# Transformer layer: graph mixing, banded attention, top-two expert feed-forward

A Trainium2 kernel in raw Bass, and a series of changes to it. Each change is traced through the code, then its result is given.

The first block runs 32 graphs of 128 tokens through embedding, graph mixing, banded attention and routing, as a software pipeline of steps `c` in groups of four on five engine queues. `sp` moves score rows through `dram["shear"]` to cut out the band, and meanwhile rewrites the experts' up-projection weights, split into high and low parts, into `dram["w_up"]`. The expert block then takes row tiles in expert order, splits and transposes them, multiplies by `w_in` and `w_out`, and adds the weighted rows to `out` with an indirect DMA. `w_in_all` lies over `qkv_split` (experts 0 to 2) and `room` (experts 3 to 7, 3840 columns each), so `load_up` may write a slice only after the attention buffers under it are finished. Within a block, ordering between the queues comes from hand-placed semaphore counts.

## The inputs

The reference program's inputs, by name, type and shape:

~~~text
x: int32 [32, 128]
mask_BS_i1_0: int32 [32, 128]
fside_BSS_graph: float32 [32, 128, 128]
L0_tok_tok_emb: float32 [30522, 192]
L0_tok_seg_emb: float32 [2, 192]
L0_tok_pos_emb: float32 [128, 192]
L0_tok_dense_w: float32 [192, 192]
L0_tok_dense_b: float32 [192]
L0_tok_ln_gamma: float32 [192]
L0_tok_ln_beta: float32 [192]
L0_attn_Wq: float32 [192, 768]
L0_attn_bq: float32 [768]
L0_attn_Wk: float32 [192, 768]
L0_attn_bk: float32 [768]
L0_attn_Wv: float32 [192, 768]
L0_attn_bv: float32 [768]
L0_attn_Wo: float32 [768, 192]
L0_attn_bo: float32 [192]
L0_ffn_Wr: float32 [8, 192]
L0_ffn_Wi: float32 [8, 768, 192]
L0_ffn_bi: float32 [8, 768]
L0_ffn_Wo: float32 [8, 192, 768]
L0_ffn_bo: float32 [8, 192]
~~~

## The kernel

This version passes the check below. Parts that the changes do not touch are left out, as marked.

~~~python
import concourse.bass as bass
from concourse import mybir
from contextlib import ExitStack
f32 = mybir.dt.float32
f32r = mybir.dt.float32r
bf16 = mybir.dt.bfloat16
i32 = mybir.dt.int32
u32 = mybir.dt.uint32
ALU = mybir.AluOpType
ACT = mybir.ActivationFunctionType
AX = mybir.AxisListType
P = 128
B, S, D = 32, 128, 192
DC = D // 2
NH, HD = 12, 64
A = NH * HD
HALF = 32
BAND = 2 * HALF + 1
G = 4
NG = B // G
SLOT = HALF + S
PITCH = NH * SLOT
HEAD_PAIRS = ((0, 4), (4, 6))
NE, F = 8, 768
FC = F // P
T = B * S
REGION = T + P
LOAD_AT = (31, 32, 33, 34, 35, 35, 36, 36)
ROW = D + 2
NOWHERE = NE * REGION
TILES = (2 * T + NE * (P - 1)) // P
NO_TOKEN = 2 * T
STEPS = T // P
EARLY, CONSTANTS = 6, 24
KC = 5
ROOM = (NE - 3) * KC * F
TERMS = ((0, 0), (1, 1), (2, 2), (0, 3), (3, 4))
def wait_apart(eng, passed, sem, value):
    if not isinstance(value, int):
        value = eng.to_reg(value)
        eng.wait_ge(passed, 1)
    if not isinstance(value, int) or value > 0:
        eng.wait_ge(sem, value)
def exists(m):
    return not isinstance(m, int) or 0 <= m < B
def wait_count(eng, sem, value):
    if not isinstance(value, int) or value > 0:
        eng.wait_ge(sem, value)
def attention_block(nc, dram, shared):
# ... lines 50 to 53 left out
    with ctx:
        def sb(name, shape, dt=f32):
            return ctx.enter_context(nc.sbuf_tensor(name, shape, dt))
        def sem(name):
            return ctx.enter_context(nc.semaphore(name))
        w_split = {m: qkv_split[:, i] for i, m in enumerate("qkv")}
        taken = [0]
        def part(a, b):
            at = taken[0]
            taken[0] += a * b
            return room[:, at:at + a * b].rearrange("p (a b) -> p a b", b=b)
        w_o = sb("w_o", [P, A // P, D])
# ... lines 66 to 89 left out
        seg_part = [sb(f"seg_part{k}", [P, D]) for k in range(2)]
        seg_pos = [sb(f"seg_pos{k}", [P, D]) for k in range(2)]
        emb = [sb(f"emb{k}", [P, D]) for k in range(2)]
        aggT = sb("aggT", [DC + 1, 2, S])
        h0 = sb("h0", [P, D])
        h_stats = sb("h_stats", [P, 6])
        h_mv = sb("h_mv", [P, 2])
        h_ve = sb("h_ve", [P, 1])
        h_rstd = sb("h_rstd", [P, 1])
        hn = sb("hn", [P, D])
        hg = sb("hg", [P, D])
        h1 = [sb(f"h1_{k}", [P, D]) for k in range(2)]
        stats1 = sb("stats1", [P, 6])
        mv1 = sb("mv1", [P, 2])
        ve1 = sb("ve1", [P, 1])
        rstd1 = sb("rstd1", [P, 1])
        x_full = sb("x_full", [P, D])
        x_cat = [sb(f"x_cat{k}", [P, 4, P]) for k in range(2)]
        h_res = sb("h_res", [P, B, D])
        xT = sb("xT", [P, 4, G * S], f32r)
        qT, kT = part(A // P, G * S), part(A // P, G * S)
        v = part(G, A)
        score = [part(NH, S) for k in range(2)]
        prob = [part(NH, S) for k in range(4)]
        up_raw = part(1, F)[:, 0, :]
        assert taken[0] <= ROOM
        zeros = prob[3][:].rearrange("p (o h) s -> p o (h s)", o=2)[:, 0, :]
        bias_row = {m: s_[:].rearrange("p (o h) s -> p o (h s)", o=2)[:, o, :]
                    for m, s_, o in (("q", score[0], 0), ("k", score[0], 1), ("v", score[1], 0))}
        band_max = sb("band_max", [P, NH])
        band_max0 = [sb(f"band_max0_{k}", [P, NH]) for k in range(2)]
        e_zero = [sb(f"e_zero{k}", [P, NH]) for k in range(2)]
        band_sum = sb("band_sum", [P, NH])
        denom = sb("denom", [P, NH])
        r_denom = sb("r_denom", [P, NH])
        p_zero = sb("p_zero", [P, NH])
        probT = sb("probT", [P, NH, S])
        oT = sb("oT", [P, A // P, S])
        h2 = [sb(f"h2_{k}", [P, D]) for k in range(2)]
        stats2 = sb("stats2", [P, 6])
        mv2 = sb("mv2", [P, 2])
        ve2 = sb("ve2", [P, 1])
        rstd2 = sb("rstd2", [P, 1])
        row_a = [sb(f"row_a{k}", [P, ROW]) for k in range(2)]
        row_b = [sb(f"row_b{k}", [P, ROW]) for k in range(2)]
        x2T = sb("x2T", [DC, 2, S])
        logits = sb("logits", [P, NE])
# ... lines 137 to 158 left out
        owner = sb("owner", [P, TILES])
        passed, jumps = (probT[:, h:h + NH // 2, :].rearrange("p h s -> p (h s)")[:, 0:TILES * NE].rearrange(
            "p (t e) -> p t e", e=NE) for h in (0, NH // 2))
        offset = sb("offset", [P, TILES])
        row_f = sb("row_f", [P, TILES])
        ps_s = ctx.enter_context(nc.psum_tensor("ps_s", [P, 1024], f32))
        ps_probT = [ctx.enter_context(nc.psum_tensor(f"ps_probT{i}", [P, 512], f32)) for i in range(2)]
        ps_o = ctx.enter_context(nc.psum_tensor("ps_o", [P, 1024], f32))
        ps_a = ctx.enter_context(nc.psum_tensor("ps_a", [P, 512], f32))
        ps_x = ctx.enter_context(nc.psum_tensor("ps_x", [P, 512], f32))
# ... lines 169 to 270 left out
        def _(sp):
# ... lines 272 to 287 left out
            for m, raw in (("q", qT), ("k", kT), ("v", v)):
                w, flat = dram["w" + m], raw[:].rearrange("p a b -> p (a b)")
                sp.dma_start(flat[:, 0:A], w[0:P]).then_inc(w_in[m], 16)
                sp.dma_start(flat[0:64, A:2 * A], w[P:D]).then_inc(w_in[m], 16)
                sp.dma_start(flat[64:P, A:2 * A], w[0:64]).then_inc(w_in[m], 16)
                sp.dma_start(flat[:, 2 * A:3 * A], w[64:D]).then_inc(w_in[m], 16)
                for p in (64, 96):
                    sp.dma_start(bias_row[m][p:p + 1, :], dram["b" + m].rearrange("(o n) -> o n", o=1)).then_inc(w_in[m], 16)
            sp.dma_start(w_router[:], dram["router"].rearrange("(c p) e -> p c e", p=DC)).then_inc(const_in, 16)
            sp.dma_start(w_o[:], dram["wo"].rearrange("(c p) e -> p c e", p=P)).then_inc(const_in, 16)
            sp.wait_ge(setup_pool, CONSTANTS)
            sp.dma_start(shear[0:P * PITCH].rearrange("(n h m) -> n h m", h=NH, m=SLOT)[:, :, 0:HALF],
                         prob[0][:, :, 0:HALF]).then_inc(pad_zero, 16)
            sp.dma_start(shear[P * PITCH:P * PITCH + HALF].rearrange("(o m) -> o m", o=1),
                         prob[0][0:1, 0, 0:HALF]).then_inc(pad_zero, 16)
            sp.dma_start(dram["w_up"][:, 4, 64:P, :].rearrange("e p f -> p e f"),
                         zeros[0:64].unsqueeze(1).broadcast_to([64, NE, F])).then_inc(zeros_out, 16)
            sp.wait_ge(pad_zero, 32)
            def store_h2(m, k):
                wait_apart(sp, setup_pool, h2_done, 3 * m + 1)
                sp.dma_start(out[bass.ds(m * S, S), :], h2[k % 2][:]).then_inc(out_free[k % 2], 16)
            def shift(c, k):
                wait_apart(sp, setup_pool, score_ev, 2 * c + 2)
                sp.dma_start(shear[0:P * PITCH].rearrange("(n h m) -> n h m", h=NH, m=SLOT)[:, :, HALF:SLOT],
                             score[k % 2][:]).then_inc(shear_out, 16)
                wait_apart(sp, setup_pool, shear_out, 16 * c + 16)
                wait_apart(sp, setup_pool, probT_mm, 3 * c - 9)
                if isinstance(c, int) and c == 3:
                    sp.wait_ge(zeros_out, 16)
                sp.dma_start(prob[k][:, :, 0:BAND],
                             bass.AP(shear.tensor, 0, [[PITCH + 1, P], [SLOT, NH], [1, BAND]])).then_inc(band_in, 16)
            def load_raw(e, c):
                value = 176 * e + 64 * c
                if not isinstance(value, int) or value > 0:
                    wait_apart(sp, setup_pool, split_out, value)
                sp.dma_start(up_raw[0:DC], dram["wi"][bass.ds(e, 1), c * DC:(c + 1) * DC, :].rearrange("o p f -> (o p) f")
                             ).then_inc(raw_in, 16)
                if c:
                    sp.dma_start(up_raw[DC:DC + 1], dram["bi"][bass.ds(e, 1), :]).then_inc(raw_in, 16)
            def store_split(e, c):
                wait_apart(sp, setup_pool, raw_lo_done, 2 * e + c + 1)
                hi, lo = up_hi, up_raw
                if c == 0:
                    parts = ((hi, 0, 96, 0, 0), (hi, 0, 64, 1, 64), (hi, 64, 96, 2, 0), (lo, 0, 96, 3, 0))
                else:
                    parts = ((hi, 0, 32, 0, 96), (hi, 32, 96, 1, 0), (hi, 0, 96, 2, 32), (lo, 0, 32, 3, 96),
                             (lo, 32, 96, 4, 0), (hi, 96, 97, 4, 64), (lo, 96, 97, 4, 96))
                for src, r0, r1, chunk, at in parts:
                    sp.dma_start(dram["w_up"][bass.ds(e, 1), chunk, at:at + r1 - r0, :].rearrange("o p f -> (o p) f"),
                                 src[r0:r1].bitcast(f32)).then_inc(split_out, 16)
            def load_up(e):
                if e < 2:
                    for m in range(2):
                        sp.wait_ge(qk_mm[m], 6 * NG)
                elif e == 2:
                    for m in range(2):
                        sp.wait_ge(v_mm[m], B)
                elif e == 3:
                    sp.wait_ge(score_mm, 2 * B)
                elif e == 4:
                    sp.wait_ge(oT_mm, 2 * B)
                    sp.wait_ge(probT_mm, 3 * B)
                elif e == NE - 1:
                    sp.wait_ge(split_out, 176 * NE)
                sp.dma_start(w_in_all[:, e].bitcast(f32), dram["w_up"][e].rearrange("c p f -> p c f")
                             ).then_inc(w_in_done, 16)
            def group(g):
                n = 4 * g
                if exists(n + 4):
                    for k in range(G):
                        wait_apart(sp, setup_pool, agg_mm, n + k + 1)
                        load_graph(n + 4 + k, k)
                for k in range(G):
                    c = n + k
                    if exists(c - 4):
                        store_h2(c - 4, k)
                    if exists(c - 1):
                        wait_apart(sp, setup_pool, band_in, 16 * c)
                    if exists(c - 2) and k % 2 == 0:
                        store_split(*((g, 0) if k else (g - 1, 1)))
                    if exists(c):
                        shift(c, k)
                    if exists(c) and k % 2 == 0:
                        load_raw(g, k // 2)
                    if isinstance(g, int):
                        for e in range(NE):
                            if LOAD_AT[e] == c:
                                load_up(e)
            group(0)
            group(1)
            with sp.Fori(2, NG - 1) as g:
                group(g)
            group(NG - 1)
            group(NG)
            group(NG + 1)
            sp.wait_ge(split_out, 176 * NE)
            sp.wait_ge(w_in_done, 16 * NE)
            for k in range(2):
                sp.wait_ge(out_free[k], 16 * (B // 2 + 1))
        @block.gpsimd
        def _(pool):
            setup = [0]
            def made(ins):
                setup[0] += 1
                ins.then_inc(setup_pool, 1)
                pool.wait_ge(setup_pool, setup[0])
            made(pool.memset(ids[:, B:B + G], 0))
            pool.wait_ge(ids_in, 32)
            pool.tensor_copy(ids4[:], ids[:, 0:G]).then_inc(staged, 1)
            pool.wait_ge(staged, 1)
            def gather(k):
                pool.indirect_dma_start(tok[k][:], None, dram["tok_emb"],
                                        bass.IndirectOffsetOnAxis(ap=ids4[:, k:k + 1], axis=0)).then_inc(tok_in[k], 16)
            for k in range(G):
                gather(k)
            made(pool.memset(seg_i[:, B:B + G], 0))
            made(pool.tensor_copy(seg_f[:], seg_i[:]))
            pool.tensor_copy(seg4[:], seg_f[:, 0:G]).then_inc(staged, 1)
# ... lines 406 to 408 left out
            made(pool.tensor_tensor(seg_diff[:], seg_diff[:], seg0[:], ALU.subtract))
            assert setup[0] == EARLY
            def embed(a, k):
                wait_apart(pool, setup_pool, agg_mm, a - 1)
# ... lines 413 to 430 left out
            def keep(a, k):
                wait_apart(pool, setup_pool, h1_done, 2 * a + 2)
                pool.tensor_tensor(h_res[:, bass.ds(a, 1), :].rearrange("p o d -> p (o d)"), h1[k % 2][:],
                                   attn_bo[:], ALU.add).then_inc(kept, 1)
            def rstd1_(a):
                rstd(h1_stat, 2 * a + 2, mv1, ve1, rstd1, 1e-5, h1_rstd, a)
            def low_part(a, k):
                wait_apart(pool, setup_pool, x_done, 3 * a + 3)
                flat = x_cat[k % 2][:].rearrange("p c s -> p (c s)")
                pool.tensor_tensor(flat[:, D:2 * D], x_full[:], flat[:, 0:D], ALU.subtract).then_inc(x_lo, 1)
            def stage_seg(g):
                wait_apart(pool, setup_pool, seg_done, 4 * g + 4)
                pool.tensor_copy(seg4[:], seg_f[:, bass.ds(4 * g + 4, G)]).then_inc(staged, 1)
                wait_apart(pool, setup_pool, staged, 2 * g + 4)
            def stage_ids(g):
                pool.tensor_copy(ids4[:], ids[:, bass.ds(4 * g + 8, G)]).then_inc(staged, 1)
                wait_apart(pool, setup_pool, staged, 2 * g + 5)
            def subtract_max(n, k):
                wait_apart(pool, setup_pool, max_done, 2 * n + 2)
                band = prob[k][:, :, 0:BAND]
                pool.tensor_tensor(band, band, all_heads(band_max0[k % 2]), ALU.subtract).then_inc(sub_done, 1)
            def low_raw(e, c):
# ... lines 453 to 457 left out
            def scatter(n, k):
                wait_apart(pool, setup_pool, placed, 9 * n + 9)
                pool.tensor_copy(row_a[k % 2][:, D + 1:D + 2], token_no[:, bass.ds(n, 1)]).then_inc(row_done, 1)
                wait_apart(pool, setup_pool, rowb_x, n + 1)
                pool.tensor_copy(row_b[k % 2][:, D + 1:D + 2], token_no[:, bass.ds(n, 1)]).then_inc(row_done, 1)
                wait_apart(pool, setup_pool, row_done, 2 * n + 2)
                for row, free, c in ((row_a, rowa_free, 0), (row_b, rowb_free, 1)):
# ... lines 465 to 522 left out
            def group(g):
                n = 4 * g
                a = n + 4
                more = exists(a)
                if more:
                    stage_seg(g)
                for k in range(G):
                    c = n + k
                    first = (0, 1, 3, 3)[k]
                    if exists(c - 1):
                        subtract_max(c - 1, (k + 3) % G)
                    if more and k == 0:
                        embed(a, 0)
                    if more and k:
                        low_part(a + (0, 0, 1, 3)[k], (0, 0, 1, 3)[k])
                    if more and k == 2:
                        affine(a + 2, 2)
                    if exists(c - 5):
                        scatter(c - 5, (k + 3) % G)
                    if more and k < 2:
                        embed(a + k + 1, k + 1)
                        rstd0(a + k)
                        affine(a + k, k)
                    if more and k == 2:
                        rstd1_(a + 2)
                        rstd0(a + 3)
                    if exists(c - 3):
                        rstd2_(c - 3)
                    if more and k == 0:
                        rstd1_(a)
                        keep(a, 0)
                    if more and k == 1:
                        rstd0(a + 2)
                        rstd1_(a + 1)
                        keep(a + 1, 1)
                        embed(a + 3, 3)
                    if more and k == 2:
                        affine(a + 3, 3)
                        keep(a + 2, 2)
                        low_part(a + 2, 2)
                        rstd1_(a + 3)
                        keep(a + 3, 3)
                    if more and k == 3:
                        stage_ids(g)
                        for j in range(G):
                            gather(j)
                    if exists(n) and k in (1, 3):
                        low_raw(g, k // 2)
# ... lines 571 to 583 left out
        def _(act):
# ... lines 585 to 596 left out
            def high(m, raw):
                act.wait_ge(w_in[m], 16 * 6)
                act.activation(w_split[m][:, 0:3, :].rearrange("p c n -> p (c n)"),
                               raw[:].rearrange("p a b -> p (a b)")[:, 0:3 * A], ACT.Copy).then_inc(w_hi, 1)
# ... lines 601 to 611 left out
            def scores(n, k, units=(0, 1)):
                if 0 in units:
                    wait_count(act, shear_out, 16 * n - 16)
                by_bank = score[k % 2][:].rearrange("p (i o) s -> p o i s", o=2)
                for u in units:
                    i0, i1 = HEAD_PAIRS[u]
                    act.wait_ge(score_mm, 2 * n + u + 1)
                    act.activation(by_bank[:, :, i0:i1, :], ps_score[:, :, 0:i1 - i0, :], ACT.Copy).then_inc(score_ev, 1)
            def exps(n, k):
# ... lines 621 to 625 left out
            def prob_t(n, k, u):
                act.wait_ge(probT_mm, 3 * n + u + 1)
                act.activation(probT[:, 4 * u:4 * u + 4, :], ps_probT[(3 * k + u) % 2][:].rearrange("p (h s) -> p h s", s=S),
                               ACT.Copy).then_inc(probT2_ev, 1)
            def fill(n, k):
                act.wait_ge(norm_done, 5 * n + 4)
                act.activation(prob[k][:, :, BAND:S], all_heads(p_zero, S - BAND), ACT.Copy).then_inc(fill_done, 1)
            def high_raw(e, c):
                act.wait_ge(raw_in, 48 * e + (16, 48)[c])
                act.activation(up_hi[0:DC + c], up_raw[0:DC + c], ACT.Copy).then_inc(raw_hi_done, 1)
            def copy_row(n, k):
                act.wait_ge(x2_done, n + 1)
                act.wait_ge(rowb_free[k % 2], 8 * (n - k) + 16 * (k // 2) + 16)
                act.activation(row_b[k % 2][:, 0:D], row_a[k % 2][:, 0:D], ACT.Copy).then_inc(rowb_x, 1)
            def o_t(n, half):
                act.wait_ge(oT_mm, 2 * n + half + 1)
                c0, c1 = ((0, 4), (4, 6))[half]
                act.activation(oT[:, c0:c1, :], ps_oT[:, c0:c1, :], ACT.Copy).then_inc(oT_ev, 1)
            def x2_t(n):
                act.wait_ge(x2T_mm, n + 1)
# ... lines 646 to 668 left out
            def group(g):
                n = 4 * g
                a = n + 4
                more = exists(a)
                for k in range(G):
                    c = n + k
                    first = (0, 1, 3, 3)[k]
                    k1, k2, k3 = (k + 3) % G, (k + 2) % G, (k + 1) % G
                    if more and k == 0:
                        act.wait_ge(staged, 2 * g + 4)
                        segment(a, 0)
                    if more and k < 3:
                        segment(a + k + 1, k + 1)
                    if exists(c):
                        scores(c, k, (0,))
                    if exists(c - 3):
                        prob_t(c - 3, k3, 1)
                    if exists(c):
                        v_low(c, k)
                    if exists(n) and k in (1, 3):
                        high_raw(g, k // 2)
                    if exists(c - 4):
                        x2_t(c - 4)
                    if exists(c):
                        scores(c, k, (1,))
                    if more and k < 3:
                        agg(a + first)
                    if exists(c - 1):
                        exps(c - 1, k1)
                    if exists(c - 3):
                        prob_t(c - 3, k3, 2)
                        o_t(c - 3, 0)
                    if more and k == 3:
                        x_t(a + 2, 2)
                    if exists(c - 3):
                        o_t(c - 3, 1)
                    if more and k:
                        x_t(a + (0, 0, 1, 3)[k], (0, 0, 1, 3)[k])
                    if more and k == 1:
                        agg(a + 2)
                    if more and k == 3:
                        qk(g + 1, 0)
                    if exists(c - 2):
                        fill(c - 2, k2)
                    if exists(c - 4):
                        copy_row(c - 4, k)
                        exp_gap(c - 4)
                    if more and k == 3:
                        for t in range(1, 6):
                            qk(g + 1, t)
# ... lines 719 to 726 left out
        def _(dve):
# ... lines 728 to 762 left out
            def maximum(n, k):
                dve.wait_ge(band_in, 16 * n + 16)
                wait_count(dve, exp_done, 2 * n - 2)
                dve.tensor_reduce(band_max[:], prob[k][:, :, 0:BAND], AX.X, ALU.max).then_inc(max_done, 1)
                dve.wait_ge(max_done, 2 * n + 1)
                dve.tensor_scalar(band_max0[k % 2][:], band_max[:], 0.0, None, ALU.max).then_inc(max_done, 1)
# ... lines 769 to 781 left out
            def prob_t(n, k):
                dve.wait_ge(probT_mm, 3 * n + 1)
                dve.tensor_copy(probT[:, 0:4, :], ps_probT[(3 * k) % 2][:].rearrange("p (h s) -> p h s", s=S)).then_inc(probT_ev, 1)
            def residual2(n, k):
# ... lines 786 to 855 left out
            def group(g):
                n = 4 * g
                a = n + 4
                more = exists(a)
                for k in range(G):
                    c = n + k
                    first = (0, 1, 3, 3)[k]
                    k1, k2, k3 = (k + 3) % G, (k + 2) % G, (k + 1) % G
                    if exists(c - 3):
                        prob_t(c - 3, k3)
                    if exists(c - 1):
                        maximum(c - 1, k1)
                    if exists(c - 5):
                        place(c - 5, k1)
                    if exists(c - 4):
                        norm2(c - 4, k)
                    if more and k == 2:
                        norm0(a + 2)
                    if exists(c):
                        v_high(c, k)
                    if more and k:
                        x_parts(a + (0, 0, 1, 3)[k], (0, 0, 1, 3)[k])
                    if exists(c - 2):
                        normalise(c - 2, k2)
                    if more and k == 2:
                        stat1(a + 2, 2)
                    if more and k < 3:
                        residual(a + first, first)
                    if exists(c - 4):
                        choose(c - 4)
                    if more and k == 3:
                        qk(g + 1, 0)
                    if more and k < 3:
                        norm0(a + first)
                    if exists(c - 3):
                        residual2(c - 3, k3)
                    if more and k == 3:
                        qk(g + 1, 1)
                    if more and k == 2:
                        x_parts(a + 2, 2)
                    if more and k == 1:
                        residual(a + 2, 2)
                    if more and k < 3:
                        stat1(a + first, first)
                    if more and k == 3:
                        for t in range(2, 6):
                            qk(g + 1, t)
# ... lines 903 to 938 left out
        def _(pe):
# ... lines 940 to 955 left out
            def turn_x(a, k, c=None):
                pe.wait_ge(x_lo, a + 1)
                wait_count(pe, xt_ev, a)
                if c is not None:
# ... lines 960 to 994 left out
            def scores(g, k, u):
# ... lines 996 to 1002 left out
                for i in range(i0, i1):
                    for o in range(2):
                        mm = pe.matmul(ps_score[:, o, i - i0, :], qT[64 * o:64 * o + 64, i, k * S:(k + 1) * S],
                                       kT[64 * o:64 * o + 64, i, k * S:(k + 1) * S], start=True, stop=True)
                mm.then_inc(score_mm, 1)
            def turn_prob(n, k, u):
                i = 3 * k + u
# ... lines 1010 to 1016 left out
                for h in range(4 * u, 4 * u + 4):
                    mm = pe.transpose(ps_probT[i % 2][:, (h % 4) * S:(h % 4 + 1) * S], prob[k][:, h, :], ident[:])
                mm.then_inc(probT_mm, 1)
            def weigh(n, k, u):
                if u == 0:
# ... lines 1022 to 1033 left out
                if u:
                    mm.then_inc(oT_mm, 1)
            def output(n):
                pe.wait_ge(oT_ev, 2 * n + 2)
# ... lines 1038 to 1076 left out
            def group(g):
                n = 4 * g
                a = n + 4
                more = exists(a)
                for k in range(G):
                    c = n + k
                    first = (0, 1, 3, 3)[k]
                    k3 = (k + 1) % G
                    mixed = [a + j for j in (0, 1, 3, 4)] if more else [B] * 4
                    turned = [a + j for j in (0, 0, 1, 2)] if more else [B] * 4
                    if exists(c - 3):
                        turn_prob(c - 3, k3, 0)
                        turn_prob(c - 3, k3, 1)
                    if exists(c):
                        scores(g, k, 0)
                    if exists(c - 5):
                        rank(c - 5)
                    if exists(c):
                        values_low(c, k, mixed[k])
                    if exists(c - 3):
                        weigh(c - 3, k3, 0)
                    if exists(c):
                        values_high(c, k, turned[k])
                    if exists(c - 4):
                        turn_x2(c - 4, k, mixed[k])
                    if exists(c):
                        scores(g, k, 1)
                    if more and k < 3:
                        mix(a + first, first, c)
                    if exists(c - 3):
                        turn_prob(c - 3, k3, 2)
                    if exists(c - 4):
                        router(c - 4, turned[k])
                    if exists(c - 3):
                        weigh(c - 3, k3, 1)
                    if more and k < 3:
                        project(a + first)
                    if more and k == 3:
                        turn_x(a + 2, 2, c)
                    if exists(c - 3):
                        weigh(c - 3, k3, 2)
                    if more and k:
                        turn_x(a + (0, 0, 1, 3)[k], (0, 0, 1, 3)[k], c)
                    if more and k == 3:
                        qk(g + 1, 0)
                        qk(g + 1, 1)
                    if exists(c - 3):
                        output(c - 3)
                    if more and k == 1:
                        mix(a + 2, 2, c)
                        project(a + 2)
                    if more and k == 3:
                        for j in range(2, 12):
                            qk(g + 1, j)
            group(0)
            group(1)
            with pe.Fori(2, NG - 1) as g:
                group(g)
            group(NG - 1)
            group(NG)
            group(NG + 1)
def expert_block(nc, dram, shared):
# ... lines 1139 to 1141 left out
    with ctx:
        def sb(name, shape, dt=f32):
            return ctx.enter_context(nc.sbuf_tensor("ffn_" + name, shape, dt))
        def sem(name):
            return ctx.enter_context(nc.semaphore("ffn_" + name))
        w_in = w_in_all
        w_out = sb("w_out", [P, NE, FC, D])
        out_b = sb("out_b", [P, NE, D])
        RING = 4
        x = [sb(f"x{k}", [P, ROW]) for k in range(RING)]
        tail = [sb(f"tail{k}", [P, ROW - D]) for k in range(RING)]
        x_cat = [sb(f"x_cat{k}", [P, 4, P]) for k in range(2)]
        xT = [sb(f"xT{k}", [P, 4, P], f32r) for k in range(2)]
        h = [sb(f"h{k}", [P, F]) for k in range(2)]
        hT = sb("hT", [P, FC, P])
        y = [sb(f"y{k}", [P, D]) for k in range(2)]
        yw = [sb(f"yw{k}", [P, D]) for k in range(2)]
        token = [sb(f"token{k}", [P, 1], i32) for k in range(2)]
        ps_xT = ctx.enter_context(nc.psum_tensor("ps_xT", [P, 512], f32))
        ps_h = [ctx.enter_context(nc.psum_tensor(f"ps_h{k}", [P, 1024], f32)) for k in range(2)]
        ps_hT = ctx.enter_context(nc.psum_tensor("ps_hT", [P, 1024], f32))
        ps_y = ctx.enter_context(nc.psum_tensor("ps_y", [P, 512], f32))
        w_out_in = [sem(f"w_out_in{e}") for e in range(NE)]
        w_ready = sem("w_ready")
        b_ready = sem("b_ready")
        x_hi = sem("x_hi")
        x_lo = sem("x_lo")
        started = sem("started")
        made_d = sem("made_d")
        filled = sem("filled")
        x_in = [sem(f"x_in{k}") for k in range(RING)]
        xT_mm = sem("xT_mm")
        xT_ev = sem("xT_ev")
        h_mm = sem("h_mm")
        gelu_done = sem("gelu_done")
        hT_mm = sem("hT_mm")
        hT_ev = sem("hT_ev")
        y_mm = sem("y_mm")
        y_done = sem("y_done")
        added = sem("added")
        block = ctx.enter_context(nc.Block())
        def load_out(e):
            nc.sync.dma_start(w_out[:, e], dram["wout"][e].rearrange("(c p) n -> p c n", p=P)).then_inc(w_out_in[e], 16)
        def fill_rows(eng, experts):
            for e in experts:
                at = eng.value_load(end_of[0:1, e:e + 1], min_val=0, max_val=NE * REGION - P)
                eng.dma_start(rows[bass.ds(at, P), :], filler[:]).then_inc(filled, 16)
        @block.sync
        def _(sp):
            sp.sem_inc(started, 1)
            fill_rows(sp, range(0, NE, 2))
            load_out(0)
            sp.dma_start(out_b[:], bass.AP(dram["bo"].tensor, 0, [[0, P], [D, NE], [1, D]])).then_inc(b_ready, 16)
            sp.wait_ge(filled, 16 * (NE + 1))
            def load(t, k):
                at = sp.value_load(row_of[0:1, bass.ds(t, 1)], min_val=0, max_val=NOWHERE)
                sp.dma_start(x[k][:], rows[bass.ds(at, P), :]).then_inc(x_in[k], 16)
            for k in range(RING):
                load(k, k)
            for e in range(1, NE):
                load_out(e)
            with sp.Fori(0, TILES // RING - 1) as r:
                for k in range(RING):
                    t = RING * r + k
                    wait_apart(sp, started, x_lo, 2 * t + 2)
                    load(t + RING, k)
            for t in range(TILES // RING * RING, TILES):
                sp.wait_ge(x_lo, 2 * (t - RING) + 2)
                load(t, t % RING)
        @block.gpsimd
        def _(pool):
            for e in range(NE):
                pool.wait_ge(w_out_in[e], 16)
                pool.sem_inc(w_ready, 1)
            def add(t, k):
                wait_apart(pool, started, y_done, 3 * t + 3)
                pool.indirect_dma_start(out, bass.IndirectOffsetOnAxis(ap=token[k][:], axis=0), yw[k][:], None,
                                        bounds_check=T - 1, oob_is_err=False, compute_op=ALU.add).then_inc(added, 16)
                wait_apart(pool, started, added, 16 * t + 16)
            with pool.Fori(0, TILES // 2) as r:
                for k in range(2):
                    add(2 * r + k, k)
            add(TILES - 1, (TILES - 1) % 2)
        @block.scalar
        def _(act):
            fill_rows(act, range(1, NE, 2))
            act.dma_start(rows[NOWHERE:NOWHERE + P, :], filler[:]).then_inc(filled, 16)
            def split(t, k, kx):
                act.wait_ge(x_in[kx], 16 * (t // RING) + 16 if isinstance(t, int) else 4 * (t - kx) + 16)
                wait_count(act, xT_mm, t - 1)
                cat = x_cat[k][:].rearrange("p c s -> p (c s)")
                act.activation(cat[:, 0:D].bitcast(f32r), x[kx][:, 0:D], ACT.Copy).then_inc(x_hi, 1)
                act.activation(cat[:, 2 * D:2 * D + 64].bitcast(f32r), x[kx][:, P:D], ACT.Copy).then_inc(x_hi, 1)
            def x_t(t, k):
                act.wait_ge(xT_mm, t + 1)
                act.activation(xT[k][:], ps_xT[:].rearrange("p (c s) -> p c s", s=P), ACT.Copy).then_inc(xT_ev, 1)
            def gelu(t, k):
                act.wait_ge(h_mm, t + 1)
                act.activation(h[k][:], ps_h[k][:, 0:F], ACT.Gelu).then_inc(gelu_done, 1)
            act.wait_ge(made_d, 4)
            split(0, 0, 0)
            split(1, 1, 1)
            x_t(0, 0)
            x_t(1, 1)
            split(2, 0, 2)
            gelu(0, 0)
            def turn(t, k, kx):
                gelu(t, k)
                x_t(t + 1, 1 - k)
                split(t + 2, k, kx)
            with act.Fori(0, (TILES - 3) // 4) as r:
                for k in range(4):
                    turn(4 * r + 1 + k, (k + 1) % 2, (k + 3) % 4)
            for t in range((TILES - 3) // 4 * 4 + 1, TILES - 2):
                turn(t, t % 2, (t + 2) % 4)
            gelu(TILES - 2, (TILES - 2) % 2)
            x_t(TILES - 1, (TILES - 1) % 2)
            gelu(TILES - 1, (TILES - 1) % 2)
        @block.vector
        def _(dve):
# ... lines 1262 to 1265 left out
            def low(t, k, kx):
                dve.wait_ge(x_hi, 2 * t + 2)
                cat = x_cat[k][:].rearrange("p c s -> p (c s)")
                dve.tensor_tensor(cat[:, D:2 * D], x[kx][:, 0:D], cat[:, 0:D], ALU.subtract).then_inc(x_lo, 1)
                if not isinstance(t, int) or t >= RING:
                    dve.wait_ge(y_done, 3 * t + 3 - 3 * RING)
                dve.tensor_copy(tail[kx][:], x[kx][:, D:ROW]).then_inc(x_lo, 1)
            def h_t(t):
                for half in range(2):
                    dve.wait_ge(hT_mm, 2 * t + half + 1)
                    c0, c1 = ((0, 4), (4, 6))[half]
                    dve.tensor_copy(hT[:, c0:c1, :], ps_hT[:, c0 * P:c1 * P].rearrange("p (c s) -> p c s", s=P)).then_inc(hT_ev, 1)
            def add_bias(t, k):
                e = dve.value_load(expert_of[0:1, bass.ds(t, 1)], min_val=0, max_val=NE - 1)
                dve.wait_ge(y_mm, t + 1)
                dve.tensor_tensor(y[k][:], ps_y[:, k * 256:k * 256 + D],
                                  out_b[:, bass.ds(e, 1), :].rearrange("p o n -> p (o n)"), ALU.add).then_inc(y_done, 1)
            def weigh(t, k, kx):
                dve.wait_ge(y_done, 3 * t + 1)
                if not isinstance(t, int) or t >= 2:
                    dve.wait_ge(added, 16 * t - 16)
                dve.tensor_scalar(yw[k][:], y[k][:], tail[kx][:, 0:1], None, ALU.mult).then_inc(y_done, 1)
# ... lines 1288 to 1294 left out
            low(1, 1, 1)
            dve.wait_ge(b_ready, 16)
            low(2, 0, 2)
            h_t(0)
            for t in range(1, 4):
                turn(t, t % 4)
            with dve.Fori(1, (TILES - 2) // 4) as r:
                for k in range(4):
                    turn(4 * r + k, k)
            for t in range((TILES - 2) // 4 * 4, TILES - 2):
                turn(t, t % 4)
            for t in range(TILES - 2, TILES):
                add_bias(t - 1, (t - 1) % 2)
                h_t(t)
                weigh(t - 1, (t - 1) % 2, (t - 1) % 4)
            add_bias(TILES - 1, (TILES - 1) % 2)
            weigh(TILES - 1, (TILES - 1) % 2, (TILES - 1) % 4)
        @block.tensor
        def _(pe):
            def turn_x(t, k):
                pe.wait_ge(x_lo, 2 * t + 1)
                wait_count(pe, xT_ev, t)
                for c in range(4):
                    mm = pe.transpose(ps_xT[:, c * P:(c + 1) * P], x_cat[k][:, c, :], ident[:])
                mm.then_inc(xT_mm, 1)
            def expert(t):
                return pe.value_load(expert_of[0:1, bass.ds(t, 1)], min_val=0, max_val=NE - 1)
            def up(t, k, e):
                pe.wait_ge(w_ready, e + 1)
                pe.wait_ge(xT_ev, t + 1)
                for c0, c1 in ((0, 512), (512, F)):
                    for i, (cx, cw) in enumerate(TERMS):
                        mm = pe.matmul(ps_h[k][:, c0:c1], xT[k][:, cx, :],
                                       w_in[:, bass.ds(e, 1), cw, c0:c1].rearrange("p o f -> p (o f)"),
                                       start=i == 0, stop=i == KC - 1)
                mm.then_inc(h_mm, 1)
            def turn_h(t, k):
                for half, (c0, c1) in enumerate(((0, 4), (4, 6))):
                    if half == 0:
                        pe.wait_ge(gelu_done, t + 1)
                    for c in range(c0, c1):
                        mm = pe.transpose(ps_hT[:, c * P:(c + 1) * P], h[k][:, c * P:(c + 1) * P], ident[:])
                    mm.then_inc(hT_mm, 1)
            def down(t, k, e):
                for c in range(FC):
                    if c in (0, 4):
                        pe.wait_ge(hT_ev, 2 * t + (1 if c == 0 else 2))
                    mm = pe.matmul(ps_y[:, k * 256:k * 256 + D], hT[:, c, :],
                                   w_out[:, bass.ds(e, 1), c, :].rearrange("p o n -> p (o n)"),
                                   start=c == 0, stop=c == FC - 1)
                mm.then_inc(y_mm, 1)
            turn_x(0, 0)
# ... lines 1347 to 1354 left out
            for t in (1, 2, 3, 4):
                turn(t, (t - 1) % 2)
            with pe.Fori(0, (TILES - 3 - 4) // 4) as r:
                for k in range(4):
                    turn(4 * r + 5 + k, k % 2)
# ... lines 1360 to 1366 left out
def tower(nc, dram):
    with ExitStack() as ctx:
        def sb(name, shape, dt=f32):
            return ctx.enter_context(nc.sbuf_tensor(name, shape, dt))
# ... lines 1371 to 1373 left out
        with ExitStack() as first_user:
            qkv_split = first_user.enter_context(nc.sbuf_tensor("qkv_split", [P, 3, KC, A], f32r))
            room = first_user.enter_context(nc.sbuf_tensor("room", [P, ROOM], f32))
# ... lines 1377 to 1379 left out
def kernel(x, mask_BS_i1_0, fside_BSS_graph, L0_tok_tok_emb, L0_tok_seg_emb, L0_tok_pos_emb, L0_tok_dense_w,
           L0_tok_dense_b, L0_tok_ln_gamma, L0_tok_ln_beta, L0_attn_Wq, L0_attn_bq, L0_attn_Wk, L0_attn_bk,
           L0_attn_Wv, L0_attn_bv, L0_attn_Wo, L0_attn_bo, L0_ffn_Wr, L0_ffn_Wi, L0_ffn_bi, L0_ffn_Wo, L0_ffn_bo):
    import numpy as np
    import concourse.bacc as bacc
    from concourse import mybir as mb
    from concourse.bass_utils import run_bass_kernel_spmd
    def turned(a, *axes):
# ... lines 1388 to 1400 left out
    dram = {n: nc.dram_tensor(f"in_{n}", a.shape, mb.dt.from_np(a.dtype), kind="ExternalInput").ap()
            for n, a in arrays.items()}
    dram["out"] = nc.dram_tensor("out_rows", (T, D), f32, kind="ExternalOutput").ap()
    dram["shear"] = nc.dram_tensor("shear", (P * PITCH + HALF,), f32, kind="Internal").ap()
    dram["w_up"] = nc.dram_tensor("w_up", (NE, KC, P, F), f32, kind="Internal").ap()
    dram["rows"] = nc.dram_tensor("rows", (NOWHERE + P, ROW), f32, kind="Internal").ap()
# ... lines 1407 to 1410 left out
~~~

## The check

Each version is built for the chip and then run in the instruction-level simulator with its race detector on. The run must end, and the outputs must be finite and agree with the reference within bounds. A version can fail by a data race (a PSUM bank conflict among them), a semaphore race, a deadlock, NaN or inf, wrong values, a read of memory that it has not written, or a refusal by the build. The simulator fills memory that was never written with NaN and refuses most reads of bytes that still belong to an earlier tile.

## Change 1, to the kernel above

~~~diff
--- before.py
+++ after.py
@@ -25,7 +25,7 @@
 FC = F // P
 T = B * S
 REGION = T + P
-LOAD_AT = (31, 32, 33, 34, 35, 35, 36, 36)
+LOAD_AT = (31, 32, 33, 28, 35, 35, 36, 36)
 ROW = D + 2
 NOWHERE = NE * REGION
 TILES = (2 * T + NE * (P - 1)) // P
@@ -343,7 +343,7 @@
                     for m in range(2):
                         sp.wait_ge(v_mm[m], B)
                 elif e == 3:
-                    sp.wait_ge(score_mm, 2 * B)
+                    pass
                 elif e == 4:
                     sp.wait_ge(oT_mm, 2 * B)
                     sp.wait_ge(probT_mm, 3 * B)
~~~

The load of expert 3's up-projection weights into `w_in_all` moves from step 34 to step 28, and its wait on `score_mm` is removed. Two things are to be checked: whether expert 3's slice of `dram["w_up"]` is completely written before `load_up(3)` reads it, and whether every `scores` matmul that reads `qT` and `kT` has finished before that load overwrites their bytes.

`store_split` issues 4 DMAs for `c == 0` and 7 otherwise, so one expert adds 11 × 16 = 176 to `split_out`. Expert 3's second half is stored at step 16. At step 28, ahead of the load, `load_raw(7, 0)` waits for 176 × 7 = 1232, which is every store issued so far. The zero rows of chunk 4 were awaited by `sp.wait_ge(zeros_out, 16)` at step 3. The source slice is complete.

Experts 0 to 2 fill `qkv_split`, so expert 3 is columns 0 to 3839 of `room`: all of `qT` (0 to 3071) and the first 768 columns of `kT`. In group 7 these hold graphs 28 to 31, and `scores` reads columns `k * S:(k + 1) * S` for each graph.

The last score wait on `sp` at step 28 is `wait_apart(sp, setup_pool, score_ev, 2 * c + 2)`, which is 58 and covers graphs 0 to 28. `probT_mm` at 75 counts the `turn_prob` units of graphs 0 to 24 and covers no `scores` matmul after graph 27. With `pass` in `load_up(3)`, six score units of graphs 29 to 31 are unordered against the load. Graph 29's first matmul reads `qT` from column 128 and `kT` from room column 3200, both inside the range being written: a data race.

Verdict: it fails with a data race.

Result: the version failed with a data race.

~~~text
RaceCondition: Single-core race (core 0)
WRITE(w_in_all) without proper synchronization with prior op READ(room) which is PE instruction #2311, but this WRITE is only synchronized with PE instructions through #2282. The current op is SDMA packets on HWDGE queue of SP (qSPDynamicHW) engines 0,1,2,3,4,5,6,7,8,9,10,11,12,13,14,15 (#247 on engine 0).
Prior Instruction I-5961 :  PE Matmult wait:S[score_ev]>=58 out=[dt.float32@ps_s_set:[[1024, 128], [1, 128]]] in=[dt.float32@room_set+3200:[[19200, 64], [1, 128]], dt.float32@room_set+128:[[19200, 64], [1, 128]]] start_tensor_calc=True stop_tensor_calc=True tile_size=(64, 128) tile_position=(0, 0) 
[cut]
~~~

## Change 2, to the kernel above

~~~diff
--- before.py
+++ after.py
@@ -25,7 +25,8 @@
 FC = F // P
 T = B * S
 REGION = T + P
-LOAD_AT = (31, 32, 33, 34, 35, 35, 36, 36)
+LOAD_AT = (30, 31, 32, 33, 34, 35)
+EARLY_EXPERTS = len(LOAD_AT)
 ROW = D + 2
 NOWHERE = NE * REGION
 TILES = (2 * T + NE * (P - 1)) // P
@@ -108,11 +109,12 @@
         h_res = sb("h_res", [P, B, D])
         xT = sb("xT", [P, 4, G * S], f32r)
         qT, kT = part(A // P, G * S), part(A // P, G * S)
+        score = [part(NH, S) for k in range(2)]
+        up_raw = part(1, F)[:, 0, :]
+        prob = [part(NH, S) for k in range(3)]
         v = part(G, A)
-        score = [part(NH, S) for k in range(2)]
-        prob = [part(NH, S) for k in range(4)]
-        up_raw = part(1, F)[:, 0, :]
-        assert taken[0] <= ROOM
+        prob.append(part(NH, S))
+        assert taken[0] == ROOM
         zeros = prob[3][:].rearrange("p (o h) s -> p o (h s)", o=2)[:, 0, :]
         bias_row = {m: s_[:].rearrange("p (o h) s -> p o (h s)", o=2)[:, o, :]
                     for m, s_, o in (("q", score[0], 0), ("k", score[0], 1), ("v", score[1], 0))}
@@ -342,13 +344,18 @@
                 elif e == 2:
                     for m in range(2):
                         sp.wait_ge(v_mm[m], B)
-                elif e == 3:
+                elif e < 5:
                     sp.wait_ge(score_mm, 2 * B)
-                elif e == 4:
+                    sp.wait_ge(shear_out, 16 * B)
+                elif e == 5:
+                    sp.wait_ge(split_out, 176 * NE)
+                    sp.wait_ge(probT_mm, 3 * (B - 3))
+                elif e == 6:
+                    sp.wait_ge(probT_mm, 3 * (B - 1))
+                    sp.wait_ge(oT_mm, 2 * (B - 3))
+                else:
+                    sp.wait_ge(probT_mm, 3 * B)
                     sp.wait_ge(oT_mm, 2 * B)
-                    sp.wait_ge(probT_mm, 3 * B)
-                elif e == NE - 1:
-                    sp.wait_ge(split_out, 176 * NE)
                 sp.dma_start(w_in_all[:, e].bitcast(f32), dram["w_up"][e].rearrange("c p f -> p c f")
                              ).then_inc(w_in_done, 16)
             def group(g):
@@ -370,7 +377,7 @@
                     if exists(c) and k % 2 == 0:
                         load_raw(g, k // 2)
                     if isinstance(g, int):
-                        for e in range(NE):
+                        for e in range(EARLY_EXPERTS):
                             if LOAD_AT[e] == c:
                                 load_up(e)
             group(0)
@@ -381,7 +388,7 @@
             group(NG)
             group(NG + 1)
             sp.wait_ge(split_out, 176 * NE)
-            sp.wait_ge(w_in_done, 16 * NE)
+            sp.wait_ge(w_in_done, 16 * EARLY_EXPERTS)
             for k in range(2):
                 sp.wait_ge(out_free[k], 16 * (B // 2 + 1))
         @block.gpsimd
@@ -1161,7 +1168,7 @@
         ps_h = [ctx.enter_context(nc.psum_tensor(f"ps_h{k}", [P, 1024], f32)) for k in range(2)]
         ps_hT = ctx.enter_context(nc.psum_tensor("ps_hT", [P, 1024], f32))
         ps_y = ctx.enter_context(nc.psum_tensor("ps_y", [P, 512], f32))
-        w_out_in = [sem(f"w_out_in{e}") for e in range(NE)]
+        weights_in = [sem(f"weights_in{e}") for e in range(NE)]
         w_ready = sem("w_ready")
         b_ready = sem("b_ready")
         x_hi = sem("x_hi")
@@ -1181,7 +1188,10 @@
         added = sem("added")
         block = ctx.enter_context(nc.Block())
         def load_out(e):
-            nc.sync.dma_start(w_out[:, e], dram["wout"][e].rearrange("(c p) n -> p c n", p=P)).then_inc(w_out_in[e], 16)
+            nc.sync.dma_start(w_out[:, e], dram["wout"][e].rearrange("(c p) n -> p c n", p=P)).then_inc(weights_in[e], 16)
+        def load_in(e):
+            nc.sync.dma_start(w_in[:, e].bitcast(f32), dram["w_up"][e].rearrange("c p f -> p c f")
+                              ).then_inc(weights_in[e], 16)
         def fill_rows(eng, experts):
             for e in experts:
                 at = eng.value_load(end_of[0:1, e:e + 1], min_val=0, max_val=NE * REGION - P)
@@ -1191,16 +1201,31 @@
             sp.sem_inc(started, 1)
             fill_rows(sp, range(0, NE, 2))
             load_out(0)
-            sp.dma_start(out_b[:], bass.AP(dram["bo"].tensor, 0, [[0, P], [D, NE], [1, D]])).then_inc(b_ready, 16)
             sp.wait_ge(filled, 16 * (NE + 1))
+            def ready(e):
+                sp.wait_ge(weights_in[e], 16 if e < EARLY_EXPERTS else 32)
+                sp.sem_inc(w_ready, 1)
             def load(t, k):
                 at = sp.value_load(row_of[0:1, bass.ds(t, 1)], min_val=0, max_val=NOWHERE)
                 sp.dma_start(x[k][:], rows[bass.ds(at, P), :]).then_inc(x_in[k], 16)
             for k in range(RING):
                 load(k, k)
+            load_out(1)
+            sp.dma_start(out_b[:], bass.AP(dram["bo"].tensor, 0, [[0, P], [D, NE], [1, D]])).then_inc(b_ready, 16)
+            ready(0)
+            for t in range(3):
+                sp.wait_ge(x_lo, 2 * t + 2)
+                load(t + RING, t)
+                load_out(t + 2)
+            for e in range(5, NE):
+                load_out(e)
+            for e in range(EARLY_EXPERTS, NE):
+                load_in(e)
             for e in range(1, NE):
-                load_out(e)
-            with sp.Fori(0, TILES // RING - 1) as r:
+                ready(e)
+            sp.wait_ge(x_lo, 2 * 3 + 2)
+            load(3 + RING, 3)
+            with sp.Fori(1, TILES // RING - 1) as r:
                 for k in range(RING):
                     t = RING * r + k
                     wait_apart(sp, started, x_lo, 2 * t + 2)
@@ -1210,9 +1235,6 @@
                 load(t, t % RING)
         @block.gpsimd
         def _(pool):
-            for e in range(NE):
-                pool.wait_ge(w_out_in[e], 16)
-                pool.sem_inc(w_ready, 1)
             def add(t, k):
                 wait_apart(pool, started, y_done, 3 * t + 3)
                 pool.indirect_dma_start(out, bass.IndirectOffsetOnAxis(ap=token[k][:], axis=0), yw[k][:], None,
@@ -1322,7 +1344,7 @@
             def up(t, k, e):
                 pe.wait_ge(w_ready, e + 1)
                 pe.wait_ge(xT_ev, t + 1)
-                for c0, c1 in ((0, 512), (512, F)):
+                for c0, c1 in [(q * P, q * P + P) for q in range(6)]:
                     for i, (cx, cw) in enumerate(TERMS):
                         mm = pe.matmul(ps_h[k][:, c0:c1], xT[k][:, cx, :],
                                        w_in[:, bass.ds(e, 1), cw, c0:c1].rearrange("p o f -> p (o f)"),
~~~

The buffers in `room` are reordered, experts 0 to 4 load one step earlier, `load_up` has new waits from expert 3 on, experts 6 and 7 load in `expert_block`, `sp` signals `w_ready`, and `up` uses 128-column pieces. Two things are to be checked: whether `load_up(5)` writes only after the last accesses to `score[1]`, `up_raw` and `prob[0]`, and whether `sp` reaches every `ready(e)` without waiting on work that needs it.

In the new order `score[1]` is columns 7680 to 9215 of `room`, `up_raw` 9216 to 9983 and `prob[0]` 9984 to 11519; expert 5 covers 7680 to 11519. `load_up(3)` already waited for `shear_out` at 512, all 32 shifts, so no `score` read is open. `split_out` at 1408 is all 8 × 11 stores, including the last from `up_raw`. `prob[0]` last serves graph 28, and `probT_mm` at 87 is three `turn_prob` units for each of graphs 0 to 28. By step 35 `sp` has issued every shift, every split and `store_h2(31)`, so the counts are reachable.

`ready(0)` needs only `load_out(0)`, issued above it. Before `ready(1)`, `sp` waits for `x_lo` at 2, 4 and 6. These come from `low` for tiles 0 to 2, fed by `split`, `x_t` and `turn_x`, none of which tests `w_ready`; `split(2, 0, 2)` precedes `gelu(0, 0)`, and `low(2, 0, 2)` precedes `h_t(0)`. The `b_ready` before `low(2, 0, 2)` belongs to a DMA already issued. On `pe`, `up` for tile 1 waits for `xT_ev` at 2, so at most tile 0's `up` can stand ahead of `turn_x` for tile 1, and `ready(0)` releases it when that tile is expert 0's. The remaining thresholds, 16 for experts 1 to 5 and 32 for 6 and 7, count DMAs issued above them.

Verdict: it passes the check.

Result: the version passed the check.

## Change 3, on top of change 2

~~~diff
--- before.py
+++ after.py
@@ -109,12 +109,11 @@
         h_res = sb("h_res", [P, B, D])
         xT = sb("xT", [P, 4, G * S], f32r)
         qT, kT = part(A // P, G * S), part(A // P, G * S)
+        v = part(G, A)
         score = [part(NH, S) for k in range(2)]
+        prob = [part(NH, S) for k in range(4)]
         up_raw = part(1, F)[:, 0, :]
-        prob = [part(NH, S) for k in range(3)]
-        v = part(G, A)
-        prob.append(part(NH, S))
-        assert taken[0] == ROOM
+        assert taken[0] <= ROOM
         zeros = prob[3][:].rearrange("p (o h) s -> p o (h s)", o=2)[:, 0, :]
         bias_row = {m: s_[:].rearrange("p (o h) s -> p o (h s)", o=2)[:, o, :]
                     for m, s_, o in (("q", score[0], 0), ("k", score[0], 1), ("v", score[1], 0))}
@@ -344,18 +343,13 @@
                 elif e == 2:
                     for m in range(2):
                         sp.wait_ge(v_mm[m], B)
-                elif e < 5:
-                    sp.wait_ge(score_mm, 2 * B)
-                    sp.wait_ge(shear_out, 16 * B)
-                elif e == 5:
+                elif e == 3:
+                    pass
+                elif e == 4:
+                    sp.wait_ge(oT_mm, 2 * B)
+                    sp.wait_ge(probT_mm, 3 * B)
+                elif e == NE - 1:
                     sp.wait_ge(split_out, 176 * NE)
-                    sp.wait_ge(probT_mm, 3 * (B - 3))
-                elif e == 6:
-                    sp.wait_ge(probT_mm, 3 * (B - 1))
-                    sp.wait_ge(oT_mm, 2 * (B - 3))
-                else:
-                    sp.wait_ge(probT_mm, 3 * B)
-                    sp.wait_ge(oT_mm, 2 * B)
                 sp.dma_start(w_in_all[:, e].bitcast(f32), dram["w_up"][e].rearrange("c p f -> p c f")
                              ).then_inc(w_in_done, 16)
             def group(g):
~~~

The buffers in `room` and most `load_up` waits return to their former arrangement, expert 3 gets no explicit wait, and the six load steps stay. Two things are to be checked: whether earlier waits on `sp` order `load_up(3)` after the last `scores` reads of `qT` and `kT`, and whether the `oT_mm` and `probT_mm` counts awaited at step 34 need nothing `sp` issues later.

Here `qT` is columns 0 to 3071 of `room` and `kT` 3072 to 6143; expert 3 covers 0 to 3839 and loads at step 33. At step 31 the same queue passed `wait_apart(sp, setup_pool, score_ev, 2 * c + 2)`, which is 64. The 64th score copy on `act` follows `act.wait_ge(score_mm, 2 * n + u + 1)`, also 64 for graph 31, unit 1. `mm.then_inc(score_mm, 1)` sits on a unit's last matmul, and the Trainium skill's page "TensorE: Matmul & The Clock Gate" states that matmuls complete in program order. Every read of `qT` and `kT` is over, so `pass` suffices.

At step 34 `load_up(4)` waits for `oT_mm` at 64 and `probT_mm` at 96, two and three per graph. By then `sp` has issued all 32 shifts, awaited `band_in` at 512 in step 32, issued every split, and issued `store_h2` through graph 30. Of its DMAs in this block, only those of `store_h2(31)` and `load_up(5)` follow. `store_h2(31)` frees `h2[1]`, which no later graph needs, so neither count depends on it. `load_up(5)` covers `v[:, 2:4]`, `score[0]` and half of `score[1]`, whose reads `oT_mm` at 64 and `shear_out` at 512 have closed.

Verdict: it passes the check.

Result: the version passed the check.
